# A change to a kernel

A Trainium2 kernel in Tile for eight cores. Each change is traced through the code before it is run; then its result is given, and at the end why.

## The inputs

From the reference program:

~~~python
kernel_name = 'mk_conv_seq_d1_conv_nchw256_70c581'
~~~

The reference program's inputs, by name, type and shape, before any split over the cores:

~~~text
x: bfloat16 [8, 256, 160, 160]
L0_conv_fusion_w: bfloat16 [256, 1024]
L0_conv_fusion_b: bfloat16 [256]
L0_conv_bn1_g: bfloat16 [256]
L0_conv_bn1_b: bfloat16 [256]
L0_conv_bn1_m: bfloat16 [256]
L0_conv_bn1_v: bfloat16 [256]
L0_conv_sa_w: bfloat16 [1, 2, 7, 7]
L0_conv_ca_w1: bfloat16 [16, 256]
L0_conv_ca_w2: bfloat16 [256, 16]
L0_conv_proj_w: bfloat16 [1024, 256]
L0_conv_proj_b: bfloat16 [1024]
L0_conv_bn2_g: bfloat16 [1024]
L0_conv_bn2_b: bfloat16 [1024]
L0_conv_bn2_m: bfloat16 [1024]
L0_conv_bn2_v: bfloat16 [1024]
~~~

## The kernel

This version passes the check below.

~~~python
import numpy as np
import concourse.bass as bass
from concourse import mybir
from concourse.expressions import smax, smin
from concourse.libnrt import (
    PhysicalAddress,
    get_dma_mask_from_physical,
    logical_to_physical_core_id,
)
BF = mybir.dt.bfloat16
F32 = mybir.dt.float32
ALU = mybir.AluOpType
ACTF = mybir.ActivationFunctionType
AX = mybir.AxisListType
POOL = mybir.EngineType.Pool
PE, DVE, ACT, SP = (mybir.EngineType.PE, mybir.EngineType.DVE, mybir.EngineType.Activation, mybir.EngineType.SP)
NIMG = 8
NB = 4
NX = 3
CRED = 2
EPS = 1e-5
def input_shard_spec():
    return {}
def kernel(tc, ins, outs):
    nc = tc.nc
    out = outs[0]
    x = ins["x"]
    pre = "L0_conv_"
    pid = nc.sync.partition_id()
    groups = [list(range(8))]
    table = np.zeros((8, 80, 16), np.float32)
    for r in range(8):
        for j in range(16):
            if 0 <= 10 * r - 3 + j < 80:
                table[r, :, j] = 1.0
    mask_d = nc.inline_tensor(table, name="rowmask")
    from contextlib import ExitStack
    with ExitStack() as es:
        cp = es.enter_context(tc.sbuf_pool(name="const", bufs=1))
        rp = es.enter_context(tc.sbuf_pool(name="recv", bufs=1))
        ps = es.enter_context(tc.psum_pool(name="ps", bufs=4))
        ps1 = es.enter_context(tc.psum_pool(name="ps1", bufs=1))
        wp = es.enter_context(tc.sbuf_pool(name="work", bufs=2, reuse_waits="tile"))
        w1p_ = es.enter_context(tc.sbuf_pool(name="work1", bufs=1, reuse_waits="tile"))
        recvs = [rp.tile([128, 7, 1600], BF, name=f"recv{i}") for i in range(NB)]
        ev_t = rp.tile([128, 8, 128], F32, name="ev")
        xms = [rp.tile([128, 2, 20, 160], BF, name=f"xm{i}") for i in range(NX)]
        xh = rp.tile([128, 2, 12, 160], BF, name="xh")
        cc = es.enter_context(tc.collective(
            replica_groups=groups, shared_outs=[r[:] for r in recvs + xms] + [ev_t[:], xh[:]],
            sems=2 * NB + 4 + NIMG))
        rs, cs = cc.sems[:NB], cc.sems[NB : 2 * NB]
        xs, xc = cc.sems[2 * NB : 2 * NB + 2], cc.sems[2 * NB + 2 : 2 * NB + 4]
        bs = cc.sems[2 * NB + 4 :]
        share = smin(smax(pid - 1, 0), 5)
        def xview(b):
            return x[b].rearrange("(t p) h w -> p t h w", p=128)
        def load_x(b):
            nc.sync.dma_start(out=xms[b % NX][:], in_=xview(b)[:, :, bass.ds(pid * 20, 20), :])
        def load_h(b):
            nc.sync.dma_start(out=xh[:, :, 0:6], in_=xview(b)[:, :, bass.ds(smax(pid * 20 - 6, 0), 6), :])
            nc.sync.dma_start(out=xh[:, :, 6:12], in_=xview(b)[:, :, bass.ds(smin(pid * 20 + 20, 154), 6), :])
        es_setup = ExitStack()
        sp = es_setup.enter_context(tc.sbuf_pool(name="setup", bufs=1))
        es_man = ExitStack()
        es.enter_context(tc.manual_schedule(engines={PE, DVE, ACT, SP}))
        fw = sp.tile([128, 2, 4, 256], BF, name="fw")
        nc.scalar.dma_start(out=fw[:], in_=ins[pre + "fusion_w"].rearrange("(o p) (s c) -> p o s c", p=128, s=4))
        bnr1 = sp.tile([10, 128], BF, name="bnr1")
        bnr2 = sp.tile([40, 128], BF, name="bnr2")
        for i, n in enumerate(["fusion_b", "bn1_g", "bn1_b", "bn1_m", "bn1_v"]):
            nc.sync.dma_start(out=bnr1[2 * i : 2 * i + 2, :], in_=ins[pre + n].rearrange("(k p) -> k p", p=128))
        load_x(0)
        load_h(0)
        mask = cp.tile([80, 16], F32, name="mask")
        nc.sync.dma_start(out=mask[:], in_=mask_d[bass.ds(pid, 1), :, :].rearrange("a p j -> (a p) j"))
        sawT = sp.tile([7, 14], BF, name="sawT")
        nc.gpsimd.dma_start(out=sawT[:], in_=ins[pre + "sa_w"].rearrange("a m y x -> x (a m y)"))
        w1 = sp.tile([16, 256], BF, name="w1")
        nc.gpsimd.dma_start(out=w1[:], in_=ins[pre + "ca_w1"][:, :])
        w2 = sp.tile([128, 2, 16], BF, name="w2")
        nc.gpsimd.dma_start(out=w2[:], in_=ins[pre + "ca_w2"].rearrange("(o p) k -> p o k", p=128))
        for i, n in enumerate(["proj_b", "bn2_g", "bn2_b", "bn2_m", "bn2_v"]):
            nc.gpsimd.dma_start(out=bnr2[8 * i : 8 * i + 8, :], in_=ins[pre + n].rearrange("(k p) -> k p", p=128))
        pw = sp.tile([128, 8, 256], BF, name="pw")
        nc.sync.dma_start(out=pw[:], in_=ins[pre + "proj_w"].rearrange("(k p) c -> p k c", p=128))
        load_x(1)
        ones_b = cp.tile([128, 128], BF, name="ones_b")
        nc.vector.memset(ones_b[:], 1.0)
        ones_f = sp.tile([128, 176], F32, name="ones_f")
        nc.vector.memset(ones_f[:], 1.0)
        sq0 = sp.tile([128, 1], F32, name="sq0")
        nc.scalar.sqrt(out=sq0[:], in_=ones_f[:, 0:1])
        id_f = cp.tile([128, 128], F32, name="id_f")
        nc.gpsimd.affine_select(out=id_f[:], in_=ones_f[:, :128], pattern=[[1, 128]], compare_op=ALU.is_equal,
                                fill=0.0, base=0, channel_multiplier=-1)
        id_b = cp.tile([128, 128], BF, name="id_b")
        nc.vector.tensor_copy(out=id_b[:], in_=id_f[:])
        idn_b = sp.tile([128, 128], BF, name="idn_b")
        nc.vector.tensor_scalar(out=idn_b[:], in0=id_f[:], scalar1=-1.0, scalar2=None, op0=ALU.mult)
        iw = sp.tile([7, 176], BF, name="iw")
        nc.gpsimd.affine_select(out=iw[:], in_=ones_f[0:7, :], pattern=[[1, 176]], compare_op=ALU.is_equal,
                                fill=0.0, base=-80, channel_multiplier=-1)
        mean_c = cp.tile([128, 1], BF, name="mean_c")
        nc.vector.memset(mean_c[:], 1.0 / 256.0)
        warm = ps.tile([128, 128], F32, name="warm", tag="mm")
        for _ in range(36):
            nc.tensor.matmul(warm[:], lhsT=ones_b[:], rhs=ones_b[:], start=True, stop=True)
        sign = [[1, 1, 1, 1], [1, 1, -1, -1], [1, -1, 1, -1], [1, -1, -1, 1]]
        wT = cp.tile([128, 4, 2, 256], BF, name="wT")
        for ph in range(4):
            pt = ps.tile([128, 2, 2, 128], F32, name="pt", tag="mm")
            for ct in range(2):
                for ot in range(2):
                    for s in range(4):
                        nc.tensor.matmul(pt[:, ct, ot, :], lhsT=fw[:, ot, s, ct * 128 : (ct + 1) * 128],
                                         rhs=(id_b if sign[ph][s] > 0 else idn_b)[:],
                                         start=(s == 0), stop=(s == 3))
            nc.vector.tensor_copy(out=wT[:, ph].rearrange("p t o -> p (t o)"), in_=pt[:].rearrange("p a b c -> p (a b c)"))
        sc1 = cp.tile([128, 2], F32, name="sc1")
        bi1 = cp.tile([128, 2], F32, name="bi1")
        sc2 = cp.tile([128, 8], F32, name="sc2")
        bi2 = cp.tile([128, 8], F32, name="bi2")
        def batchnorm(rows, n, sc, bi, half_bias):
            bnp = ps1.tile([128, 5 * n], BF, name="bnp", tag="sm")
            nc.tensor.transpose(bnp[:], rows[:], id_b[0 : 5 * n, 0 : 5 * n])
            vt = sp.tile([128, 5 * n], F32, name=f"vt{n}")
            nc.vector.tensor_copy(out=vt[:], in_=bnp[:])
            cb, g, be, m, v = [vt[:, i * n : (i + 1) * n] for i in range(5)]
            sd_ = sp.tile([128, n], F32, name=f"sd{n}")
            nc.vector.tensor_scalar(out=sd_[:], in0=v, scalar1=EPS, scalar2=None, op0=ALU.add)
            nc.scalar.sqrt(out=sd_[:], in_=sd_[:])
            t = sp.tile([128, n], F32, name=f"bt{n}")
            nc.vector.tensor_tensor(out=t[:], in0=cb, in1=m, op=ALU.subtract)
            nc.vector.reciprocal(out=sd_[:], in_=sd_[:])
            inv = sp.tile([128, n], F32, name=f"inv{n}")
            nc.vector.tensor_tensor(out=inv[:], in0=g, in1=sd_[:], op=ALU.mult)
            nc.vector.tensor_scalar(out=sc[:], in0=inv[:], scalar1=0.5, scalar2=None, op0=ALU.mult)
            nc.vector.tensor_tensor(out=t[:], in0=t[:], in1=inv[:], op=ALU.mult)
            nc.vector.tensor_tensor(out=t[:], in0=t[:], in1=be, op=ALU.add)
            nc.vector.tensor_scalar(out=bi[:], in0=t[:], scalar1=half_bias, scalar2=None, op0=ALU.mult)
        band = cp.tile([80, 14, 80], BF, name="band")
        def band_part(c0):
            n = min(32, 80 - c0)
            bp = ps.tile([80, 32, 14], F32, name="bp", tag="mm")
            for k in range(n):
                co = c0 + k
                nc.tensor.matmul(bp[:, k, :], lhsT=iw[:, 83 - co : 163 - co], rhs=sawT[:], start=True, stop=True)
            nc.scalar.copy(out=band[:, :, c0 : c0 + n], in_=bp[:, :n, :].rearrange("p c m -> p m c"))
        w1T = cp.tile([128, 2, 16], F32, name="w1T")
        w2T = cp.tile([16, 256], F32, name="w2T")
        pwT = cp.tile([128, 2, 1024], BF, name="pwT")
        def mlp_weights():
            w1p = ps1.tile([128, 2, 16], BF, name="w1p", tag="sm")
            for t in range(2):
                nc.tensor.transpose(w1p[:, t, :], w1[:, t * 128 : (t + 1) * 128], id_b[0:16, 0:16])
            nc.scalar.copy(out=w1T[:], in_=w1p[:])
            w2p = ps1.tile([16, 2, 128], BF, name="w2p", tag="sm")
            for t in range(2):
                nc.tensor.transpose(w2p[:, t, :], w2[:, t, :], id_b[:])
            nc.scalar.copy(out=w2T[:], in_=w2p[:].rearrange("k t o -> k (t o)"))
        def proj_weights(ct):
            pp = ps.tile([128, 1024], BF, name="pp", tag="mm")
            for k in range(8):
                nc.tensor.transpose(pp[:, k * 128 : (k + 1) * 128], pw[:, k, ct * 128 : (ct + 1) * 128], id_b[:])
            nc.scalar.copy(out=pwT[:, ct, :], in_=pp[:])
        fused_, fh_, fm_, so_, st_, mean_, mx_, sd_t, sts_, pws_, rt_ = ({} for _ in range(11))
        def conv1x1(n, which, ot):
            if n not in fused_:
                fused_[n] = w1p_.tile([128, 2, 10, 80], BF, name="fused")
                fh_[n] = w1p_.tile([128, 2, 6, 80], BF, name="fh")
                fm_[n] = w1p_.tile([128, 16, 80], BF, name="fm")
            src, r0, rows, dst, d0 = {"h": (xh, 0, 6, fh_[n], 0), 0: (xms[n % NX], 0, 5, fused_[n], 0),
                                      1: (xms[n % NX], 10, 5, fused_[n], 5)}[which]
            acc = ps.tile([128, rows, 80], F32, name="acc", tag="mm")
            for k in range(8):
                ph, ct = k // 2, k % 2
                dy, dx = ph // 2, ph % 2
                nc.tensor.matmul(
                    acc[:], lhsT=wT[:, ph, ct, ot * 128 : (ot + 1) * 128],
                    rhs=src[:, ct, r0 + dy : r0 + 2 * rows : 2, dx::2],
                    start=(k == 0), stop=(k == 7))
            nc.scalar.activation(out=dst[:, ot, d0 : d0 + rows, :], in_=acc[:], func=ACTF.Relu,
                                 scale=sc1[:, ot : ot + 1], bias=bi1[:, ot : ot + 1])
        def halves_max(n, which):
            for dst, src in {"h": ((slice(0, 3), fh_[n][:, :, 0:3]), (slice(13, 16), fh_[n][:, :, 3:6])),
                             0: ((slice(3, 8), fused_[n][:, :, 0:5]),), 1: ((slice(8, 13), fused_[n][:, :, 5:10]),)}[which]:
                nc.vector.tensor_tensor(out=fm_[n][:, dst, :], in0=src[:, 0], in1=src[:, 1], op=ALU.max)
        def row(n, j, ot):
            if j < 3:
                return fh_[n][:, ot, j, :]
            if j >= 13:
                return fh_[n][:, ot, j - 10, :]
            return fused_[n][:, ot, j - 3, :]
        def pool_rows(n, g):
            if g == 0:
                mean_[n] = ps1.tile([80, 16], F32, name="mean_p", tag="sm")
                mx_[n] = wp.tile([80, 16], F32, name="mx")
            for j in range(8 * g, 8 * g + 8):
                for ot in range(2):
                    nc.tensor.matmul(mean_[n][:, j : j + 1], lhsT=row(n, j, ot), rhs=mean_c[:],
                                     start=(ot == 0), stop=(ot == 1))
            tr = ps1.tile([80, 8, 128], BF, name="tr")
            for k in range(8):
                nc.tensor.transpose(tr[:, k, :], fm_[n][:, 8 * g + k, :], id_b[:])
            nc.vector.tensor_reduce(out=mx_[n][:, 8 * g : 8 * g + 8], in_=tr[:], axis=AX.X, op=ALU.max)
        def conv7(n):
            mp = wp.tile([80, 2, 16], BF, name="mp")
            nc.vector.tensor_tensor(out=mp[:, 0, :], in0=mean_[n][:], in1=mask[:], op=ALU.mult)
            nc.vector.tensor_tensor(out=mp[:, 1, :], in0=mx_[n][:], in1=mask[:], op=ALU.mult)
            cv = ps1.tile([80, 10], F32, name="cv", tag="sm")
            for i in range(14):
                nc.tensor.matmul(cv[:], lhsT=band[:, i, :], rhs=mp[:, i // 7, i % 7 : i % 7 + 10],
                                 start=(i == 0), stop=(i == 13))
            sg = wp.tile([80, 10], F32, name="sg")
            nc.scalar.activation(out=sg[:], in_=cv[:], func=ACTF.Sigmoid)
            sd = w1p_.tile([80, 10, 80], BF, name="sd")
            for c in range(2):
                nc.vector.tensor_tensor(out=sd[:, 5 * c : 5 * c + 5], in0=id_b[0:80, 0:80].unsqueeze(1).to_broadcast([80, 5, 80]),
                                        in1=sg[:, 5 * c : 5 * c + 5].unsqueeze(2).to_broadcast([80, 5, 80]), op=ALU.mult)
            sd_t[n] = sd
        def spatial(n):
            sb = ps1.tile([128, 2, 512], F32, name="sb", tag="pair")
            for c in range(2):
                nc.tensor.matmul(sb[:, c, 0:400], lhsT=ones_b[0:80, :], rhs=sd_t[n][:, 5 * c : 5 * c + 5, :], start=True, stop=True)
            so = wp.tile([128, 2, 800], BF, name="so")
            st = wp.tile([128, 4], F32, name="st")
            for ot in range(2):
                nc.vector.scalar_tensor_tensor(
                    out=so[:, ot].rearrange("p (a b) -> p a b", a=2),
                    in0=fused_[n][:, ot].rearrange("p (a r) w -> p a (r w)", a=2), scalar=1.0,
                    in1=sb[:, :, 0:400], op0=ALU.mult, op1=ALU.mult, accum_out=st[:, ot : ot + 1])
            hm = w1p_.tile([128, 2, 400], BF, name="hm")
            nc.vector.tensor_tensor(out=hm[:], in0=so[:, :, 0:400], in1=so[:, :, 400:800], op=ALU.max)
            nc.vector.tensor_reduce(out=st[:, 2:4], in_=hm[:], axis=AX.X, op=ALU.max)
            so_[n], st_[n] = so, st
        def stats0(n):
            stp = ps1.tile([4, 128], F32, name="stp", tag="sm")
            nc.tensor.transpose(stp[:], st_[n][:], id_f[:])
            stT = wp.tile([4, 128], F32, name="stT")
            nc.vector.tensor_copy(out=stT[:], in_=stp[:])
            sts_[n] = stT
        def stats1(n):
            p0 = 32 * (n % 4)
            ev = ev_t[p0 : p0 + 4]
            inc = cc.remote_dma_broadcast_einops(ev, sts_[n][:], remote_sem=bs[n], repeat="R p c -> S p R c")
            cc.wait_inc(bs[n], inc, acquire=[ev])
        def channel0(n):
            p0 = 32 * (n % 4)
            rt = ps.tile([128, 8, 4], F32, name="rt", tag="mm")
            for r in range(8):
                nc.tensor.transpose(rt[:, r, :], ev_t[p0 : p0 + 4, r, :], id_f[p0 : p0 + 4, p0 : p0 + 4])
            pv = wp.tile([128, 2, 2], F32, name="pv")
            nc.vector.tensor_reduce(out=pv[:, :, 0], in_=rt[:, :, 0:2].rearrange("p r k -> p k r"), axis=AX.X, op=ALU.add)
            nc.vector.tensor_reduce(out=pv[:, :, 1], in_=rt[:, :, 2:4].rearrange("p r k -> p k r"), axis=AX.X, op=ALU.max)
            nc.vector.tensor_scalar(out=pv[:, :, 0], in0=pv[:, :, 0], scalar1=1.0 / 6400.0, scalar2=None, op0=ALU.mult)
            rt_[n] = pv
        def channel1(n):
            pv = rt_[n]
            hpz = ps.tile([16, 2], F32, name="hpz", tag="mm")
            for t in range(2):
                nc.tensor.matmul(hpz[:], lhsT=w1T[:, t, :], rhs=pv[:, t, :], start=(t == 0), stop=(t == 1))
            hr = wp.tile([16, 2], F32, name="hr")
            hs = wp.tile([16, 1], F32, name="hs")
            nc.scalar.activation(out=hr[:], in_=hpz[:], func=ACTF.Relu, accum_out=hs[:])
            rt_[n] = hs
        def channel2(n):
            cm_p = ps.tile([128, 2], F32, name="cm_p", tag="mm")
            for t in range(2):
                nc.tensor.matmul(cm_p[:, t : t + 1], lhsT=w2T[:, t * 128 : (t + 1) * 128], rhs=rt_[n][:], start=True, stop=True)
            chm = wp.tile([128, 2], F32, name="chm")
            nc.scalar.activation(out=chm[:], in_=cm_p[:], func=ACTF.Sigmoid)
            w = wp.tile([128, 2, 1024], BF, name="pws")
            for t in range(2):
                nc.vector.tensor_scalar(out=w[:, t, :], in0=pwT[:, t, :], scalar1=chm[:, t : t + 1], scalar2=None, op0=ALU.mult)
            pws_[n] = w
        def to_rank0(arm):
            dst = logical_to_physical_core_id(arm.logical - arm.logical % 8)
            pa = PhysicalAddress.from_phys(dst)
            return dict(pid=pa.pnc, routing_id=pa.rid, dma_engine_mask=get_dma_mask_from_physical(arm.pa.phys, dst))
        def engines_from(arm, r):
            src = logical_to_physical_core_id(arm.logical - arm.logical % 8 + r)
            return bin(get_dma_mask_from_physical(src, arm.pa.phys)).count("1")
        def credit(sem, aps):
            sig = cc.remote_sem_update_broadcast(sem, release=aps)
            assert sig.ins.remote_sem_inc() == 8 * CRED
            cc.wait_inc(sem, CRED, acquire=aps)
        def send(q, mine):
            recv = recvs[q % NB]
            for arm in tc.SwitchCoreId([POOL], n=128):
                rank = arm.logical % 8
                if rank:
                    if q >= NB:
                        cc.wait_inc(cs[q % NB], CRED, block_collective=True)
                    cc.remote_dma(recv[:, rank - 1], mine, remote_sem=rs[q % NB], **to_rank0(arm))
                else:
                    if q >= NB:
                        credit(cs[q % NB], [recv[:]])
                    cc.wait_inc(rs[q % NB], sum(engines_from(arm, r) for r in range(1, 8)), acquire=[recv[:]])
        def load_next(m):
            fx = fxp.tile([128, 1, 10, 160], BF, name="fx")
            with tc.If(pid > 0):
                nc.sync.dma_start(out=fx[:], in_=xview(m)[:, bass.ds(share % 2, 1), bass.ds(share // 2 * 10, 10), :])
                load_h(m)
                load_x(m)
            fx_[m] = fx
        def forward(m):
            xm, fx = xms[m % NX], fx_[m]
            for arm in tc.SwitchCoreId([POOL], n=128):
                rank = arm.logical % 8
                if rank and rank < 7:
                    cc.wait_inc(xc[m % 2], CRED, block_collective=True)
                    t, r0 = (rank - 1) % 2, (rank - 1) // 2 * 10
                    o, i = (xm[:, t, r0 : r0 + 10, :], fx[:, 0]) if r0 < 20 else (xh[:, t, 6:12, :], fx[:, 0, 0:6])
                    cc.remote_dma(o, i, remote_sem=xs[m % 2], **to_rank0(arm))
                elif rank:
                    cc.wait_inc(xc[m % 2], CRED, acquire=[xm[:]])
                else:
                    credit(xc[m % 2], [xm[:], xh[:]])
                    cc.wait_inc(xs[m % 2], sum(engines_from(arm, r) for r in range(1, 7)), acquire=[xm[:], xh[:]])
        prs, obs, fx_ = {}, {}, {}
        def proj(b, u, s):
            c, t = u // 2, u % 2
            so, w = so_[b], pws_[b]
            if s == 0:
                prs[b, u] = wp.tile([128, 2, 2, 400], BF, name="pr")
            pr = prs[b, u]
            acc = ps.tile([128, 400], F32, name="acc", tag="mm")
            for ct in range(2):
                nc.tensor.matmul(acc[:], lhsT=w[:, ct, s * 256 + t * 128 : s * 256 + t * 128 + 128],
                                 rhs=so[:, ct, c * 400 : (c + 1) * 400], start=(ct == 0), stop=(ct == 1))
            k = s * 2 + t
            nc.scalar.activation(out=pr[:, s // 2, s % 2, :], in_=acc[:], func=ACTF.Relu,
                                 scale=sc2[:, k : k + 1], bias=bi2[:, k : k + 1])
        def idwt(b, u):
            c, t = u // 2, u % 2
            pr, m = prs[b, u], xms[b % NX]
            tu = w1p_.tile([128, 2, 2, 400], BF, name="tu")
            vv = w1p_.tile([128, 2, 2, 400], BF, name="vv")
            nc.vector.tensor_tensor(out=tu[:, 0], in0=pr[:, :, 0], in1=pr[:, :, 1], op=ALU.add)
            nc.vector.tensor_tensor(out=tu[:, 1], in0=pr[:, :, 0], in1=pr[:, :, 1], op=ALU.subtract)
            nc.vector.tensor_tensor(out=vv[:, :, 0], in0=tu[:, :, 0], in1=tu[:, :, 1], op=ALU.add)
            nc.vector.tensor_tensor(out=vv[:, :, 1], in0=tu[:, :, 0], in1=tu[:, :, 1], op=ALU.subtract)
            ob = op.tile([128, 1600], BF, name="obt")
            o4 = ob[:].rearrange("p (r y c z) -> p r y c z", r=5, y=2, z=2)
            x4 = m[:, t, 10 * c : 10 * c + 10, :].rearrange("p (r y) (c z) -> p r y c z", y=2, z=2)
            for dy in range(2):
                nc.vector.tensor_tensor(out=o4[:, :, dy], in0=vv[:, dy].rearrange("p z (r c) -> p r c z", r=5),
                                        in1=x4[:, :, dy], op=ALU.add)
            obs[b, u] = ob
        def emit(b, u):
            c, t = u // 2, u % 2
            q = b * 4 + u
            ob = obs[b, u]
            send(q, ob[:])
            ov = out[b, t * 128 : (t + 1) * 128].rearrange("p (r h y) w -> p r h (y w)", r=8, h=2)
            recv, last = recvs[q % NB], recvs[(q - 1) % NB]
            with tc.If(pid == 0):
                if q:
                    nc.sync.clobber_nop([nc.sync.lower_ap(last[:, 0:4])])
                nc.sync.dma_start(out=ov[:, 0, c], in_=ob[:])
                nc.sync.dma_start(out=ov[:, 1:5, c], in_=recv[:, 0:4])
                if q:
                    nc.sync.clobber_nop([nc.sync.lower_ap(last[:, 4:7])])
                nc.sync.dma_start(out=ov[:, 5:8, c], in_=recv[:, 4:7])
        def P(b, u):
            return [lambda s=s: proj(b, u, s) for s in range(4)]
        def A(n, *which):
            return [lambda w=w, ot=ot: conv1x1(n, w, ot) for w in which for ot in range(2)] if n < NIMG else []
        def F(n, f, *args):
            if n < NIMG:
                f(n, *args)
        def run(*streams):
            todo = [((i + 0.5) / len(s), k, f) for k, s in enumerate(streams) for i, f in enumerate(s)]
            for _, _, f in sorted(todo, key=lambda e: e[:2]):
                f()
        batchnorm(bnr1, 2, sc1, bi1, 1.0)
        sg0 = sp.tile([128, 1], F32, name="sg0")
        run(A(0, 0))
        halves_max(0, 0)
        run(A(0, "h"))
        halves_max(0, "h")
        load_h(1)
        batchnorm(bnr2, 8, sc2, bi2, 0.5)
        nc.scalar.activation(out=sg0[:], in_=ones_f[:, 0:1], func=ACTF.Sigmoid)
        pool_rows(0, 0)
        run(A(0, 1))
        halves_max(0, 1)
        for c0 in (0, 32, 64):
            band_part(c0)
        pool_rows(0, 1)
        mlp_weights()
        conv7(0)
        proj_weights(0)
        proj_weights(1)
        spatial(0)
        stats0(0)
        stats1(0)
        es_setup.close()
        op = es.enter_context(tc.sbuf_pool(name="ob", bufs=3, reuse_waits="tile"))
        fxp = es.enter_context(tc.sbuf_pool(name="fx", bufs=1, reuse_waits="tile"))
        run(A(1, "h"))
        load_h(2)
        load_x(2)
        run(A(1, 0)[:1])
        channel0(0)
        channel1(0)
        channel2(0)
        run(P(0, 0))
        run(A(1, 0)[1:])
        idwt(0, 0)
        emit(0, 0)
        run(P(0, 1), A(1, 1))
        halves_max(1, "h")
        halves_max(1, 0)
        idwt(0, 1)
        emit(0, 1)
        halves_max(1, 1)
        pool_rows(1, 0)
        pool_rows(1, 1)
        run(P(0, 2))
        conv7(1)
        idwt(0, 2)
        emit(0, 2)
        run(P(0, 3))
        spatial(1)
        stats0(1)
        idwt(0, 3)
        stats1(1)
        emit(0, 3)
        run(A(2, "h", 0, 1))
        for w in ("h", 0, 1):
            halves_max(2, w)
        pool_rows(2, 0)
        channel0(1)
        channel1(1)
        channel2(1)
        pool_rows(2, 1)
        conv7(2)
        for b in range(1, NIMG):
            n, m = b + 1, b + 2
            if m < NIMG:
                load_next(m)
            F(n, spatial)
            run(P(b, 0))
            F(n, stats0)
            idwt(b, 0)
            emit(b, 0)
            if m < NIMG:
                forward(m)
            F(n, stats1)
            run(P(b, 1))
            idwt(b, 1)
            emit(b, 1)
            run(P(b, 2), A(m, "h", 0))
            idwt(b, 2)
            emit(b, 2)
            F(m, halves_max, "h")
            F(m, halves_max, 0)
            F(m, pool_rows, 0)
            run(P(b, 3), A(m, 1))
            F(m, halves_max, 1)
            F(n, channel0)
            F(m, pool_rows, 1)
            F(n, channel1)
            F(n, channel2)
            idwt(b, 3)
            emit(b, 3)
            F(m, conv7)
~~~

## The check

Each version is built for the chip and then run in the instruction-level simulator with its race detector on. The run must end, and the outputs must be finite and agree with the reference within bounds. A version can fail by a data race, a semaphore race, a deadlock, NaN or inf, wrong values, a read of memory that it has not written, or a refusal by the build. The simulator fills memory that was never written with NaN and refuses most reads of bytes that still belong to an earlier tile. Tile gives a tile its slot at its first write; tiles of one tag take their slots in the order in which the code first writes them, while other ready work may be reordered; a deadlock over slots is found when the kernel is built. The race detector takes semaphore waits and drains, with what follows from them, as order. Queue order serves between TensorE's matmuls and transposes, except in the row-tile case below; on another engine it does not order a compute instruction's write after an earlier compute instruction's read, whatever the distance. It also counts as data races, when nothing orders them, two engines on one PSUM bank and 32-partition quadrant, reads included; two matmuls from different row tiles of one tiling mode into one bank and quadrant; and two Pool instructions in which different Q7 cores both read or both write the same 16 partitions, the cores being counted from each operand's start partition. A wait on an engine's compute instruction covers its earlier compute instructions. Most reads of SBUF or PSUM bytes last written under another tensor's name are refused, padding included.

## Change 1, to the kernel above

~~~diff
--- before.py
+++ after.py
@@ -48,15 +48,18 @@
         xh = rp.tile([128, 2, 12, 160], BF, name="xh")
         cc = es.enter_context(tc.collective(
             replica_groups=groups, shared_outs=[r[:] for r in recvs + xms] + [ev_t[:], xh[:]],
-            sems=2 * NB + 4 + NIMG))
+            sems=2 * NB + 3 * NIMG))
         rs, cs = cc.sems[:NB], cc.sems[NB : 2 * NB]
-        xs, xc = cc.sems[2 * NB : 2 * NB + 2], cc.sems[2 * NB + 2 : 2 * NB + 4]
-        bs = cc.sems[2 * NB + 4 :]
+        xs, xc = cc.sems[2 * NB : 2 * NB + NIMG], cc.sems[2 * NB + NIMG : 2 * NB + 2 * NIMG]
+        bs = cc.sems[2 * NB + 2 * NIMG :]
         share = smin(smax(pid - 1, 0), 5)
         def xview(b):
             return x[b].rearrange("(t p) h w -> p t h w", p=128)
         def load_x(b):
             nc.sync.dma_start(out=xms[b % NX][:], in_=xview(b)[:, :, bass.ds(pid * 20, 20), :])
+        def load_x0():
+            for c in range(2):
+                nc.sync.dma_start(out=xms[0][:, :, 10 * c : 10 * c + 10], in_=xview(0)[:, :, bass.ds(pid * 20 + 10 * c, 10), :])
         def load_h(b):
             nc.sync.dma_start(out=xh[:, :, 0:6], in_=xview(b)[:, :, bass.ds(smax(pid * 20 - 6, 0), 6), :])
             nc.sync.dma_start(out=xh[:, :, 6:12], in_=xview(b)[:, :, bass.ds(smin(pid * 20 + 20, 154), 6), :])
@@ -64,13 +67,24 @@
         sp = es_setup.enter_context(tc.sbuf_pool(name="setup", bufs=1))
         es_man = ExitStack()
         es.enter_context(tc.manual_schedule(engines={PE, DVE, ACT, SP}))
+        ones_b = cp.tile([128, 128], BF, name="ones_b")
+        nc.vector.memset(ones_b[:], 1.0)
+        ones_f = sp.tile([128, 176], F32, name="ones_f")
+        nc.vector.memset(ones_f[:], 1.0)
+        sq0 = sp.tile([128, 1], F32, name="sq0")
+        id_f = cp.tile([128, 128], F32, name="id_f")
+        nc.gpsimd.affine_select(out=id_f[:], in_=ones_f[:, :128], pattern=[[1, 128]], compare_op=ALU.is_equal,
+                                fill=0.0, base=0, channel_multiplier=-1)
+        iw = sp.tile([7, 176], BF, name="iw")
+        nc.gpsimd.affine_select(out=iw[:], in_=ones_f[0:7, :], pattern=[[1, 176]], compare_op=ALU.is_equal,
+                                fill=0.0, base=-80, channel_multiplier=-1)
         fw = sp.tile([128, 2, 4, 256], BF, name="fw")
         nc.scalar.dma_start(out=fw[:], in_=ins[pre + "fusion_w"].rearrange("(o p) (s c) -> p o s c", p=128, s=4))
         bnr1 = sp.tile([10, 128], BF, name="bnr1")
         bnr2 = sp.tile([40, 128], BF, name="bnr2")
         for i, n in enumerate(["fusion_b", "bn1_g", "bn1_b", "bn1_m", "bn1_v"]):
-            nc.sync.dma_start(out=bnr1[2 * i : 2 * i + 2, :], in_=ins[pre + n].rearrange("(k p) -> k p", p=128))
-        load_x(0)
+            nc.scalar.dma_start(out=bnr1[2 * i : 2 * i + 2, :], in_=ins[pre + n].rearrange("(k p) -> k p", p=128))
+        load_x0()
         load_h(0)
         mask = cp.tile([80, 16], F32, name="mask")
         nc.sync.dma_start(out=mask[:], in_=mask_d[bass.ds(pid, 1), :, :].rearrange("a p j -> (a p) j"))
@@ -85,26 +99,15 @@
         pw = sp.tile([128, 8, 256], BF, name="pw")
         nc.sync.dma_start(out=pw[:], in_=ins[pre + "proj_w"].rearrange("(k p) c -> p k c", p=128))
         load_x(1)
-        ones_b = cp.tile([128, 128], BF, name="ones_b")
-        nc.vector.memset(ones_b[:], 1.0)
-        ones_f = sp.tile([128, 176], F32, name="ones_f")
-        nc.vector.memset(ones_f[:], 1.0)
-        sq0 = sp.tile([128, 1], F32, name="sq0")
         nc.scalar.sqrt(out=sq0[:], in_=ones_f[:, 0:1])
-        id_f = cp.tile([128, 128], F32, name="id_f")
-        nc.gpsimd.affine_select(out=id_f[:], in_=ones_f[:, :128], pattern=[[1, 128]], compare_op=ALU.is_equal,
-                                fill=0.0, base=0, channel_multiplier=-1)
         id_b = cp.tile([128, 128], BF, name="id_b")
         nc.vector.tensor_copy(out=id_b[:], in_=id_f[:])
         idn_b = sp.tile([128, 128], BF, name="idn_b")
         nc.vector.tensor_scalar(out=idn_b[:], in0=id_f[:], scalar1=-1.0, scalar2=None, op0=ALU.mult)
-        iw = sp.tile([7, 176], BF, name="iw")
-        nc.gpsimd.affine_select(out=iw[:], in_=ones_f[0:7, :], pattern=[[1, 176]], compare_op=ALU.is_equal,
-                                fill=0.0, base=-80, channel_multiplier=-1)
         mean_c = cp.tile([128, 1], BF, name="mean_c")
         nc.vector.memset(mean_c[:], 1.0 / 256.0)
         warm = ps.tile([128, 128], F32, name="warm", tag="mm")
-        for _ in range(36):
+        for _ in range(30):
             nc.tensor.matmul(warm[:], lhsT=ones_b[:], rhs=ones_b[:], start=True, stop=True)
         sign = [[1, 1, 1, 1], [1, 1, -1, -1], [1, -1, 1, -1], [1, -1, -1, 1]]
         wT = cp.tile([128, 4, 2, 256], BF, name="wT")
@@ -122,7 +125,7 @@
         sc2 = cp.tile([128, 8], F32, name="sc2")
         bi2 = cp.tile([128, 8], F32, name="bi2")
         def batchnorm(rows, n, sc, bi, half_bias):
-            bnp = ps1.tile([128, 5 * n], BF, name="bnp", tag="sm")
+            bnp = ps.tile([128, 5 * n], BF, name="bnp", tag="mm")
             nc.tensor.transpose(bnp[:], rows[:], id_b[0 : 5 * n, 0 : 5 * n])
             vt = sp.tile([128, 5 * n], F32, name=f"vt{n}")
             nc.vector.tensor_copy(out=vt[:], in_=bnp[:])
@@ -151,11 +154,11 @@
         w2T = cp.tile([16, 256], F32, name="w2T")
         pwT = cp.tile([128, 2, 1024], BF, name="pwT")
         def mlp_weights():
-            w1p = ps1.tile([128, 2, 16], BF, name="w1p", tag="sm")
+            w1p = ps.tile([128, 2, 16], BF, name="w1p", tag="mm")
             for t in range(2):
                 nc.tensor.transpose(w1p[:, t, :], w1[:, t * 128 : (t + 1) * 128], id_b[0:16, 0:16])
             nc.scalar.copy(out=w1T[:], in_=w1p[:])
-            w2p = ps1.tile([16, 2, 128], BF, name="w2p", tag="sm")
+            w2p = ps.tile([16, 2, 128], BF, name="w2p", tag="mm")
             for t in range(2):
                 nc.tensor.transpose(w2p[:, t, :], w2[:, t, :], id_b[:])
             nc.scalar.copy(out=w2T[:], in_=w2p[:].rearrange("k t o -> k (t o)"))
@@ -164,7 +167,7 @@
             for k in range(8):
                 nc.tensor.transpose(pp[:, k * 128 : (k + 1) * 128], pw[:, k, ct * 128 : (ct + 1) * 128], id_b[:])
             nc.scalar.copy(out=pwT[:, ct, :], in_=pp[:])
-        fused_, fh_, fm_, so_, st_, mean_, mx_, sd_t, sts_, pws_, rt_ = ({} for _ in range(11))
+        fused_, fh_, fm_, so_, st_, mean_, mx_, sd_t, sts_, pws_, rt_, sg_ = ({} for _ in range(12))
         def conv1x1(n, which, ot):
             if n not in fused_:
                 fused_[n] = w1p_.tile([128, 2, 10, 80], BF, name="fused")
@@ -214,6 +217,9 @@
                                  start=(i == 0), stop=(i == 13))
             sg = wp.tile([80, 10], F32, name="sg")
             nc.scalar.activation(out=sg[:], in_=cv[:], func=ACTF.Sigmoid)
+            sg_[n] = sg
+        def spread(n):
+            sg = sg_[n]
             sd = w1p_.tile([80, 10, 80], BF, name="sd")
             for c in range(2):
                 nc.vector.tensor_tensor(out=sd[:, 5 * c : 5 * c + 5], in0=id_b[0:80, 0:80].unsqueeze(1).to_broadcast([80, 5, 80]),
@@ -281,9 +287,11 @@
         def engines_from(arm, r):
             src = logical_to_physical_core_id(arm.logical - arm.logical % 8 + r)
             return bin(get_dma_mask_from_physical(src, arm.pa.phys)).count("1")
-        def credit(sem, aps):
+        def signal(sem, aps):
             sig = cc.remote_sem_update_broadcast(sem, release=aps)
             assert sig.ins.remote_sem_inc() == 8 * CRED
+        def credit(sem, aps):
+            signal(sem, aps)
             cc.wait_inc(sem, CRED, acquire=aps)
         def send(q, mine):
             recv = recvs[q % NB]
@@ -308,16 +316,20 @@
             xm, fx = xms[m % NX], fx_[m]
             for arm in tc.SwitchCoreId([POOL], n=128):
                 rank = arm.logical % 8
-                if rank and rank < 7:
-                    cc.wait_inc(xc[m % 2], CRED, block_collective=True)
+                if rank:
+                    cc.wait_inc(xc[m], CRED, block_collective=True)
                     t, r0 = (rank - 1) % 2, (rank - 1) // 2 * 10
                     o, i = (xm[:, t, r0 : r0 + 10, :], fx[:, 0]) if r0 < 20 else (xh[:, t, 6:12, :], fx[:, 0, 0:6])
-                    cc.remote_dma(o, i, remote_sem=xs[m % 2], **to_rank0(arm))
-                elif rank:
-                    cc.wait_inc(xc[m % 2], CRED, acquire=[xm[:]])
+                    if rank < 7:
+                        cc.remote_dma(o, i, remote_sem=xs[m], **to_rank0(arm))
                 else:
-                    credit(xc[m % 2], [xm[:], xh[:]])
-                    cc.wait_inc(xs[m % 2], sum(engines_from(arm, r) for r in range(1, 7)), acquire=[xm[:], xh[:]])
+                    cc.wait_inc(xc[m], CRED, acquire=[xm[:]])
+        def invite(m):
+            xm = xms[m % NX]
+            for arm in tc.SwitchCoreId([POOL], n=128):
+                if arm.logical % 8 == 0:
+                    signal(xc[m], [xm[:], xh[:]])
+                    cc.wait_inc(xs[m], sum(engines_from(arm, r) for r in range(1, 7)), acquire=[xm[:], xh[:]])
         prs, obs, fx_ = {}, {}, {}
         def proj(b, u, s):
             c, t = u // 2, u % 2
@@ -378,20 +390,22 @@
         sg0 = sp.tile([128, 1], F32, name="sg0")
         run(A(0, 0))
         halves_max(0, 0)
+        band_part(0)
+        run(A(0, 1))
+        halves_max(0, 1)
         run(A(0, "h"))
         halves_max(0, "h")
         load_h(1)
+        pool_rows(0, 0)
+        band_part(32)
+        pool_rows(0, 1)
+        band_part(64)
         batchnorm(bnr2, 8, sc2, bi2, 0.5)
         nc.scalar.activation(out=sg0[:], in_=ones_f[:, 0:1], func=ACTF.Sigmoid)
-        pool_rows(0, 0)
-        run(A(0, 1))
-        halves_max(0, 1)
-        for c0 in (0, 32, 64):
-            band_part(c0)
-        pool_rows(0, 1)
+        conv7(0)
         mlp_weights()
-        conv7(0)
         proj_weights(0)
+        spread(0)
         proj_weights(1)
         spatial(0)
         stats0(0)
@@ -402,68 +416,59 @@
         run(A(1, "h"))
         load_h(2)
         load_x(2)
-        run(A(1, 0)[:1])
+        halves_max(1, "h")
         channel0(0)
         channel1(0)
         channel2(0)
         run(P(0, 0))
-        run(A(1, 0)[1:])
+        run(A(1, 0, 1))
+        halves_max(1, 0)
+        halves_max(1, 1)
         idwt(0, 0)
         emit(0, 0)
-        run(P(0, 1), A(1, 1))
-        halves_max(1, "h")
-        halves_max(1, 0)
+        pool_rows(1, 0)
+        pool_rows(1, 1)
+        run(P(0, 1))
+        conv7(1)
         idwt(0, 1)
         emit(0, 1)
-        halves_max(1, 1)
-        pool_rows(1, 0)
-        pool_rows(1, 1)
-        run(P(0, 2))
-        conv7(1)
-        idwt(0, 2)
-        emit(0, 2)
-        run(P(0, 3))
+        spread(1)
         spatial(1)
         stats0(1)
-        idwt(0, 3)
         stats1(1)
-        emit(0, 3)
-        run(A(2, "h", 0, 1))
-        for w in ("h", 0, 1):
-            halves_max(2, w)
-        pool_rows(2, 0)
-        channel0(1)
-        channel1(1)
-        channel2(1)
-        pool_rows(2, 1)
-        conv7(2)
-        for b in range(1, NIMG):
+        for b in range(NIMG):
             n, m = b + 1, b + 2
-            if m < NIMG:
-                load_next(m)
-            F(n, spatial)
-            run(P(b, 0))
-            F(n, stats0)
-            idwt(b, 0)
-            emit(b, 0)
-            if m < NIMG:
-                forward(m)
-            F(n, stats1)
-            run(P(b, 1))
-            idwt(b, 1)
-            emit(b, 1)
-            run(P(b, 2), A(m, "h", 0))
+            if b:
+                if 2 < m < NIMG:
+                    load_next(m)
+                run(P(b, 0))
+                F(n, spread)
+                idwt(b, 0)
+                emit(b, 0)
+                if 2 < m < NIMG:
+                    forward(m)
+                F(n, spatial)
+                F(n, stats0)
+                F(n, stats1)
+                run(P(b, 1))
+                idwt(b, 1)
+                emit(b, 1)
+            run(P(b, 2))
+            run(A(m, "h", 0))
             idwt(b, 2)
             emit(b, 2)
             F(m, halves_max, "h")
             F(m, halves_max, 0)
             F(m, pool_rows, 0)
-            run(P(b, 3), A(m, 1))
+            run(P(b, 3))
+            run(A(m, 1))
             F(m, halves_max, 1)
             F(n, channel0)
             F(m, pool_rows, 1)
             F(n, channel1)
             F(n, channel2)
+            F(m, conv7)
             idwt(b, 3)
             emit(b, 3)
-            F(m, conv7)
+            if 2 < m + 1 < NIMG:
+                invite(m + 1)
~~~

### Trace

1. Diff, in order:
   - Collective semaphores go to `2 * NB + 3 * NIMG`. `xs` and `xc` become one per image, and `bs` starts at `2 * NB + 2 * NIMG`.
   - `load_x0` splits the load of `xms[0]` in two.
   - `ones_b`, `ones_f`, `id_f` and `iw` move to the front. `bnr1` loads move to the ACT queue. The warm-up goes from 36 to 30 matmuls.
   - `bnp`, `w1p` and `w2p` move from tag `sm` (1 buffer) to `mm` (4).
   - `conv7` is cut after `sg`; `spread` writes `sd`.
   - `credit` is split into `signal` plus a wait.
   - `forward` on rank 0 keeps only the `xc` wait. A new `invite` holds rank 0's signal and its `xs` wait.
   - The prologue is reordered. The loop starts at b=0, with `invite(m + 1)` at the end of a trip.

2. Semaphore slices. NB=4 and NIMG=8 give 8+24=32. `rs` is 0..3, `cs` 4..7, `xs` 8..15, `xc` 16..23, `bs` 24..31. Each image has its own `xs` and `xc`, so increments of two images cannot meet one wait.

3. Front section. `load_x0` covers rows 0..9 and 10..19 of `xms[0]`, from DRAM rows pid*20 and pid*20+10: whole and disjoint. `ones_f` is written by VectorE before both `affine_select` calls and before `nc.scalar.sqrt(out=sq0[:], ...)`. `id_b` and `idn_b` still follow `id_f`. `bnr1` rows 0..9 are all loaded before the transpose. Nothing is read unwritten.

4. PSUM. `bnp` is at most 40 bf16 = 80 bytes; `w1p` is 64 bytes, `w2p` 512. Each fits one bank. Totals stay at `mm` 4 + `sm` 1 + `tr` 1 + `pair` 2 = 8 banks. Can `sm` lock up? Image 0: `mean_p` is written in `pool_rows(0, 0)` and last read in `conv7(0)`, and only then comes `cv`; no other `sm` tile lies between, since batchnorm moved to `mm`. Image 1: `pool_rows(1, 0)`, `pool_rows(1, 1)`, `conv7(1)`, then `stp`. In trip b, `stp` for n precedes `mean_p` for m, and `conv7(m)` follows. That closes in order.

5. Single-buffer SBUF tags. `sd` is written in `spread(n)` and read in `spatial(n)` before the next spread. `fused` of n is last read in `spatial(n)`, ahead of `run(A(m, "h", 0))` in every trip; for b=0, `spatial(1)` precedes the loop. `fh` and `fm` of n are consumed by `pool_rows(n, 1)` earlier still. `sg` and `mp` have two buffers. `band` parts 0, 32 and 64 are all written before `conv7(0)`. No fault here.

6. Halo buffer. `load_h(1)` follows `A(0, "h")`, and `load_h(2)` follows `A(1, "h")`. `load_h(3)` sits in `load_next(3)` at b=1, after `A(2, "h")` at b=0. Tile tracks these local accesses.

7. When the handshake runs. The condition `2 < m + 1 < NIMG` at b=0 has m=2, so `invite(3)` is the first. At b=1, m=3: `load_next(3)`, then `emit(1, 0)` with q=4, then `forward(3)`. The last is b=4, m=6: `invite(7)`, whose `forward(7)` is at b=5. Each forwarded image 3..7 gets one invite.

8. Rank 0 in `invite(3)`: `signal(xc[m], [xm[:], xh[:]])`, then `cc.wait_inc(xs[m], sum(engines_from(arm, r) for r in range(1, 7)), acquire=[xm[:], xh[:]])`. This stands in an arm of `tc.SwitchCoreId([POOL], n=128)`, so the wait is part of Pool's own branch. Who increments `xs[3]`? Only `cc.remote_dma(o, i, remote_sem=xs[m], ...)` in `forward(3)` on ranks 1..6.

9. Can ranks 1..6 reach `forward(3)` while rank 0 stands there? Their own `invite(3)` arm does nothing. Their next Pool collective is `send(4, ...)` in `emit(1, 0)`. With q=4 and `q >= NB`, it does `cc.wait_inc(cs[q % NB], CRED, block_collective=True)`, a wait on `cs[0]` for 2. Could an earlier signal have raised `cs[0]`? For q=0..3 the `q >= NB` test is false and no credit is sent. So `cs[0]` is 0 until rank 0 runs `credit(cs[q % NB], [recv[:]])` for q=4.

10. Rank 0 issues that credit in `send(4)`, written after `invite(3)`. The cycle is: rank 0's Pool waits for `xs[3]`; `xs[3]` comes from `forward(3)` on ranks 1..6; these are held in `send(4)` for `cs[0]`; `cs[0]` comes from rank 0's `send(4)`, behind its own `xs[3]` wait. In the version before, `forward` came after `emit(b, 0)` on both sides, so rank 0's credit for q preceded its `xs` wait and no cycle existed.

11. Could Pool take `send(4)` before `invite(3)` on rank 0? Pool is not in `manual_schedule`, so reordering of ready work must be tested. The invite needs the release of `xms[0]` and `xh`: the last readers are `idwt(0, 3)` and `A(2, "h")`, both before `emit(0, 3)`. The send needs `ob` of (1, 0), from `idwt(1, 0)`, later on VectorE's fixed order. So the invite is ready sooner as well as written first. The schedule is the same for all cores, since arms are chosen at run time. An inversion would need the scheduler to prefer later, less ready work.

12. SP adds a second hold. `load_next(3)` writes `xms[0]` and `xh`, which the invite acquires, and it stands before the output DMAs of `emit(1, 0)` in SP's manual order. That does not hold up the credit itself: `recv[0]` was read by `emit(0, 0)`, already issued. The decisive cycle stays the Pool one.

13. Remaining place: rank 7 waits on `xc[m]` and sends nothing; its `o, i` slice is of `xh` and is unused. `signal` raises `xc` on all eight ranks and each waits for `CRED`. No miscount.

14. Weighing. Buffers, banks and counts close. The `xs` wait placed in `invite`, one emit too early, forms a cross-core cycle at image 3 that the written order meets on every run. No race or wrong value is met before it. The forecast is a hang, with the small reserve that Pool's schedule might invert the two blocks.

Verdict before the run: it deadlocks (chance of passing: 10 in 100).

### Result

The version passed the check.

## Why change 1 passed

A near version deadlocked:

~~~text
concourse.bass_interp.DeadlockException: Deadlock detected!
Tile bnp_514 (needed by I-515, InstMatmult from kernel.py::129) is waiting for a slot of tag 'sm' of pool 'ps1' (bufs=1); all of that tag's slots are held by mean_p_408.
If the tiles on a line above must be live at the same time, raise bufs= for their tag or give some of them another tag.
Core 0, ins I-517, InstTensorCopy from kernel.py::131 deadlocked waiting for instruction I-515, InstMatmult from kernel.py::129 to complete in instruction I-517
Core 0, ins I-519, InstTensorScalarPtr from kernel.py::134 deadlocked waiting for instruction I-517, InstTensorCopy from kernel.py::131 to complete in instruction I-519
[cut]
~~~

From that version to this one (the hunks that bear on the fault; 4 others are left out):

~~~diff
--- before.py
+++ after.py
@@ -126,5 +126,5 @@
         bi2 = cp.tile([128, 8], F32, name="bi2")
         def batchnorm(rows, n, sc, bi, half_bias):
-            bnp = ps1.tile([128, 5 * n], BF, name="bnp", tag="sm")
+            bnp = ps.tile([128, 5 * n], BF, name="bnp", tag="mm")
             nc.tensor.transpose(bnp[:], rows[:], id_b[0 : 5 * n, 0 : 5 * n])
             vt = sp.tile([128, 5 * n], F32, name=f"vt{n}")
~~~

The easiest break is the reordered prologue. `pool_rows(0, 0)` now opens `mean_p` in the single `sm` slot of `ps1`, and `batchnorm(bnr2, 8, sc2, bi2, 0.5)` runs before `conv7(0)`, where VectorE last reads `mean_p` to write `mp[:, 0, :]`. The line that keeps this right is `bnp = ps.tile([128, 5 * n], BF, name="bnp", tag="mm")`.

The near version had `bnp` under `tag="sm"` of `ps1`. Its message says `bnp_514` waits for that slot, held by `mean_p_408`, and that I-517, the copy into `vt`, waits for I-515, the transpose. VectorE is in `manual_schedule`, so the `mp` product that would free `mean_p` stands behind that copy: a cycle, found at build. The rule, from the check's text and the message, is that a tile takes its slot at first write and a one-slot tag admits no second live tile.

In the kernel before change 1, `batchnorm(bnr2, ...)` preceded `pool_rows(0, 0)`, so `bnp` did not meet a live `mean_p`. There `w1p` and `w2p` were written in `sm` between `pool_rows(0, 0)` and `conv7(0)`, but ScalarE reads them, so VectorE could still reach the `mp` product and free the slot. Under `mm`, the four tiles before `bnp` are the two `acc` of `A(0, "h")` and two `bp`; their ScalarE reads come earlier, so a slot comes free.

The handshake also holds. The `xs` wait in `invite` only declares a count, so rank 0 goes on to the credit of `send(4, ...)`.

On a chip. No chip run of this version is shown, and a pass in the simulator leaves that open.

The trace in hindsight. Step 8 went wrong: "the wait is part of Pool's own branch". It assumed that `cc.wait_inc(xs[m], ..., acquire=[xm[:], xh[:]])` stops Pool. Without `block_collective=True` it executes nothing and holds no engine, inside a Switch arm too; rank 0's later accesses to `xms[0]` and `xh` wait.

The printed code separates the two forms: `send` and `forward` add `block_collective=True` where the collective queue must stop, and `invite` does not. Step 10's cycle, which step 14 repeats as its conclusion, therefore loses its first edge: rank 0 issues the `cs[0]` credit, ranks 1 to 6 pass `send(4, ...)` and reach `forward(3)`. Step 11 argues over an order that no longer matters.

Step 12 says `load_next(3)` holds rank 0's SP, but its writes stand under `with tc.If(pid > 0):`, so rank 0 does not issue them. Step 4 was right and had the real risk: no `sm` tile lies between `mean_p` and `cv`, because `bnp` moved to `mm` and `mlp_weights()` moved both to `mm` and behind `conv7(0)`.

To carry over. When a prologue is reordered around a one-buffer PSUM tag, check whether any tile of that tag is first written while an earlier one still awaits a reader that stands behind the new tile's own reader on one manually scheduled engine. Before building a cross-core cycle, check whether each `cc.wait_inc` carries `block_collective=True`.
